# Reordered start-up and per-pair schedule, with lookup ids converted to fp32 on the scalar engine

A Trainium2 kernel in raw Bass, reviewed for correctness before it was run.

## The reference

~~~python
import numpy as np
import jax
import jax.numpy as jnp
def _softmax(x, axis=-1):
    return jax.nn.softmax(x, axis=axis)
def _gelu(x):
    return jax.nn.gelu(x, approximate=True)
def _silu(x):
    return jax.nn.silu(x)
def _sigmoid(x):
    return jax.nn.sigmoid(x)
def _layernorm(x, axis=-1, eps=1e-05):
    m = jnp.mean(x, axis=axis, keepdims=True)
    v = jnp.var(x, axis=axis, keepdims=True)
    return (x - m) / jnp.sqrt(v + eps)
def _scatter_add(tgt, idx, src, axis=0):
    return tgt.at[idx].add(src)
def _segment_sum(src, seg, n):
    return jax.ops.segment_sum(src, seg, n)
kernel_name = 'mk_dlrm_tower_d1_rec_r8_7f3dee'
def setup_inputs(seed: int=0):
    np.random.seed(seed)
    _w = jnp.asarray
    def _rec_inputs():
        import jax
        import jax.numpy as jnp
        _tk = jax.random.key(seed)
        ids = jnp.stack([jax.random.randint(jax.random.fold_in(_tk, 200 + f), (2048,), 0, v, jnp.int32) for f, v in enumerate([125000, 1000, 12500, 1000, 1000, 1250, 12500, 1250, 12500, 1000, 12500, 1000, 1250, 1250, 12500, 1250, 1250, 1000, 1000, 1250, 1250, 12500, 12500, 1250, 1250, 12500])], axis=1)
        tbl_0 = 0.05 * jax.random.normal(jax.random.fold_in(_tk, 500 + 0), (125000, 128), jnp.float32)
        tbl_1 = 0.05 * jax.random.normal(jax.random.fold_in(_tk, 500 + 1), (1000, 128), jnp.float32)
        tbl_2 = 0.05 * jax.random.normal(jax.random.fold_in(_tk, 500 + 2), (12500, 128), jnp.float32)
        tbl_3 = 0.05 * jax.random.normal(jax.random.fold_in(_tk, 500 + 3), (1000, 128), jnp.float32)
        tbl_4 = 0.05 * jax.random.normal(jax.random.fold_in(_tk, 500 + 4), (1000, 128), jnp.float32)
        tbl_5 = 0.05 * jax.random.normal(jax.random.fold_in(_tk, 500 + 5), (1250, 128), jnp.float32)
        tbl_6 = 0.05 * jax.random.normal(jax.random.fold_in(_tk, 500 + 6), (12500, 128), jnp.float32)
        tbl_7 = 0.05 * jax.random.normal(jax.random.fold_in(_tk, 500 + 7), (1250, 128), jnp.float32)
        tbl_8 = 0.05 * jax.random.normal(jax.random.fold_in(_tk, 500 + 8), (12500, 128), jnp.float32)
        tbl_9 = 0.05 * jax.random.normal(jax.random.fold_in(_tk, 500 + 9), (1000, 128), jnp.float32)
        tbl_10 = 0.05 * jax.random.normal(jax.random.fold_in(_tk, 500 + 10), (12500, 128), jnp.float32)
        tbl_11 = 0.05 * jax.random.normal(jax.random.fold_in(_tk, 500 + 11), (1000, 128), jnp.float32)
        tbl_12 = 0.05 * jax.random.normal(jax.random.fold_in(_tk, 500 + 12), (1250, 128), jnp.float32)
        tbl_13 = 0.05 * jax.random.normal(jax.random.fold_in(_tk, 500 + 13), (1250, 128), jnp.float32)
        tbl_14 = 0.05 * jax.random.normal(jax.random.fold_in(_tk, 500 + 14), (12500, 128), jnp.float32)
        tbl_15 = 0.05 * jax.random.normal(jax.random.fold_in(_tk, 500 + 15), (1250, 128), jnp.float32)
        tbl_16 = 0.05 * jax.random.normal(jax.random.fold_in(_tk, 500 + 16), (1250, 128), jnp.float32)
        tbl_17 = 0.05 * jax.random.normal(jax.random.fold_in(_tk, 500 + 17), (1000, 128), jnp.float32)
        tbl_18 = 0.05 * jax.random.normal(jax.random.fold_in(_tk, 500 + 18), (1000, 128), jnp.float32)
        tbl_19 = 0.05 * jax.random.normal(jax.random.fold_in(_tk, 500 + 19), (1250, 128), jnp.float32)
        tbl_20 = 0.05 * jax.random.normal(jax.random.fold_in(_tk, 500 + 20), (1250, 128), jnp.float32)
        tbl_21 = 0.05 * jax.random.normal(jax.random.fold_in(_tk, 500 + 21), (12500, 128), jnp.float32)
        tbl_22 = 0.05 * jax.random.normal(jax.random.fold_in(_tk, 500 + 22), (12500, 128), jnp.float32)
        tbl_23 = 0.05 * jax.random.normal(jax.random.fold_in(_tk, 500 + 23), (1250, 128), jnp.float32)
        tbl_24 = 0.05 * jax.random.normal(jax.random.fold_in(_tk, 500 + 24), (1250, 128), jnp.float32)
        tbl_25 = 0.05 * jax.random.normal(jax.random.fold_in(_tk, 500 + 25), (12500, 128), jnp.float32)
        _rk = jax.random.fold_in(_tk, 7)
        r_dense_features = -0.000292821 + 1.00034 * jax.random.normal(jax.random.fold_in(_rk, 101), (2048, 128), jnp.float32)
        W_top1 = 0.0405887 * jax.random.normal(jax.random.fold_in(_tk, 801), (607, 512), jnp.float32)
        W_top2 = 0.0441942 * jax.random.normal(jax.random.fold_in(_tk, 802), (512, 256), jnp.float32)
        W_top3 = 0.0625 * jax.random.normal(jax.random.fold_in(_tk, 803), (256, 1), jnp.float32)
        b_top1 = jnp.zeros((512,), jnp.float32)
        b_top2 = jnp.zeros((256,), jnp.float32)
        return (r_dense_features, ids, tbl_0, tbl_1, tbl_2, tbl_3, tbl_4, tbl_5, tbl_6, tbl_7, tbl_8, tbl_9, tbl_10, tbl_11, tbl_12, tbl_13, tbl_14, tbl_15, tbl_16, tbl_17, tbl_18, tbl_19, tbl_20, tbl_21, tbl_22, tbl_23, tbl_24, tbl_25, W_top1, b_top1, W_top2, b_top2, W_top3)
    r_dense_features, ids, tbl_0, tbl_1, tbl_2, tbl_3, tbl_4, tbl_5, tbl_6, tbl_7, tbl_8, tbl_9, tbl_10, tbl_11, tbl_12, tbl_13, tbl_14, tbl_15, tbl_16, tbl_17, tbl_18, tbl_19, tbl_20, tbl_21, tbl_22, tbl_23, tbl_24, tbl_25, W_top1, b_top1, W_top2, b_top2, W_top3 = _rec_inputs()
    def _L0_rec_setup():
        import jax, jax.numpy as jnp
        import numpy as np
        F = 26
        _TRIU_I, _TRIU_J = np.triu_indices(F + 1, k=1)
        key = jax.random.key(seed)
        k1, k2 = jax.random.split(key)
        B, D = (4096, 128)
        dense_features = jax.random.normal(k1, (B, D), dtype=jnp.float32)
        sparse_features = jax.random.normal(k2, (B, F, D), dtype=jnp.float32)
        return {'dense_features': dense_features, 'sparse_features': sparse_features}
    _L0_rec_all = _L0_rec_setup()
    _L0_rec_in = {k: v for k, v in _L0_rec_all.items() if k in ()}
    del _L0_rec_all
    return {'r_dense_features': r_dense_features, 'ids': ids, 'tbl_0': tbl_0, 'tbl_1': tbl_1, 'tbl_2': tbl_2, 'tbl_3': tbl_3, 'tbl_4': tbl_4, 'tbl_5': tbl_5, 'tbl_6': tbl_6, 'tbl_7': tbl_7, 'tbl_8': tbl_8, 'tbl_9': tbl_9, 'tbl_10': tbl_10, 'tbl_11': tbl_11, 'tbl_12': tbl_12, 'tbl_13': tbl_13, 'tbl_14': tbl_14, 'tbl_15': tbl_15, 'tbl_16': tbl_16, 'tbl_17': tbl_17, 'tbl_18': tbl_18, 'tbl_19': tbl_19, 'tbl_20': tbl_20, 'tbl_21': tbl_21, 'tbl_22': tbl_22, 'tbl_23': tbl_23, 'tbl_24': tbl_24, 'tbl_25': tbl_25, 'W_top1': W_top1, 'b_top1': b_top1, 'W_top2': W_top2, 'b_top2': b_top2, 'W_top3': W_top3}
def reference(r_dense_features, ids, tbl_0, tbl_1, tbl_2, tbl_3, tbl_4, tbl_5, tbl_6, tbl_7, tbl_8, tbl_9, tbl_10, tbl_11, tbl_12, tbl_13, tbl_14, tbl_15, tbl_16, tbl_17, tbl_18, tbl_19, tbl_20, tbl_21, tbl_22, tbl_23, tbl_24, tbl_25, W_top1, b_top1, W_top2, b_top2, W_top3):
    import jax
    import jax.numpy as jnp
    def _L0_rec_ref(dense_features, sparse_features):
        import jax, jax.numpy as jnp
        import numpy as np
        F = 26
        _TRIU_I, _TRIU_J = np.triu_indices(F + 1, k=1)
        combined = jnp.concatenate([dense_features[:, None, :], sparse_features], axis=1)
        interactions = jnp.einsum('bfd,bgd->bfg', combined, combined)
        interactions_flat = interactions[:, _TRIU_I, _TRIU_J]
        return jnp.concatenate([dense_features, interactions_flat], axis=1)
    e = jnp.stack([tbl_0[ids[:, 0]], tbl_1[ids[:, 1]], tbl_2[ids[:, 2]], tbl_3[ids[:, 3]], tbl_4[ids[:, 4]], tbl_5[ids[:, 5]], tbl_6[ids[:, 6]], tbl_7[ids[:, 7]], tbl_8[ids[:, 8]], tbl_9[ids[:, 9]], tbl_10[ids[:, 10]], tbl_11[ids[:, 11]], tbl_12[ids[:, 12]], tbl_13[ids[:, 13]], tbl_14[ids[:, 14]], tbl_15[ids[:, 15]], tbl_16[ids[:, 16]], tbl_17[ids[:, 17]], tbl_18[ids[:, 18]], tbl_19[ids[:, 19]], tbl_20[ids[:, 20]], tbl_21[ids[:, 21]], tbl_22[ids[:, 22]], tbl_23[ids[:, 23]], tbl_24[ids[:, 24]], tbl_25[ids[:, 25]]], axis=1)
    z = _L0_rec_ref(r_dense_features, e)
    z = z.reshape(z.shape[0], -1)
    h = jnp.concatenate([z, r_dense_features], axis=1)
    h = jnp.maximum(h @ W_top1 + b_top1, 0.0)
    h = jnp.maximum(h @ W_top2 + b_top2, 0.0)
    y = h @ W_top3
    return y
_drawn_inputs = setup_inputs
def setup_inputs(seed=0):
    import zlib
    import numpy as np
    out = dict(_drawn_inputs(seed))
    spreads = {'b_top1': (0.0, 0.1), 'b_top2': (0.0, 0.1)}
    factors = {}
    for name, (base, spread) in spreads.items():
        noise = np.random.default_rng([zlib.crc32(name.encode()), seed]).standard_normal(out[name].shape)
        drawn = base * np.exp(spread * noise) if base else spread * noise
        out[name] = jnp.asarray(drawn.astype(out[name].dtype))
    for name, factor in factors.items():
        out[name] = (out[name] * factor).astype(out[name].dtype)
    return out
~~~

## The kernel before

This version passed the check below.

~~~python
import concourse.bass as bass
from concourse import mybir
from contextlib import ExitStack
P = 128
TABLES = 26
F = TABLES + 1
HALF = F // 2
QUAD = 32
QUADS = P // QUAD
GROUP = 4
LOOKED_UP = 11
GATHERED = TABLES - LOOKED_UP
GROUPS = -(-GATHERED // GROUP)
LOOK_GROUPS = -(-LOOKED_UP // 2)
COLS = 4
COL_LOADS = -(-LOOKED_UP // COLS)
LOOK_FIRST = 3
SLOTS = 2
FLIP_BANKS = 3
MARK_SLOTS = 4
FEAT_PITCH = 28
F_PER_CHUNK = 9
CHUNKS = F // F_PER_CHUNK
CHUNK = F_PER_CHUNK * HALF
G_EXT = F + HALF
BANK = 512
def pair_index(i, j):
    return i * F - i * (i + 1) // 2 + (j - i - 1)
def feature_order(table_rows):
    by_size = sorted(range(TABLES), key=lambda t: table_rows[t])
    small = by_size[LOOKED_UP - 1::-1]
    return [t for t in range(TABLES) if t not in small] + small
def row_chunk(rows):
    return max(r for r in range(1, P + 1) if rows % r == 0)
def tower(nc, dense_columns, ids_by_sample, ids_in_pairs, row_numbers, tables, small_rows, eye, w1_pairs, w1, b1,
          w2, b2, w3, out):
    fp32, fp32r, i32 = mybir.dt.float32, mybir.dt.float32r, mybir.dt.int32
    ALU = mybir.AluOpType
    ACT = mybir.ActivationFunctionType
    batch, H1, H2 = dense_columns.shape[1], w1.shape[1], w2.shape[1]
    tiles = batch // P
    pairs = tiles // 2
    H1C, H2C = H1 // P, H2 // P
    PAIRS = F * (F - 1) // 2
    order = feature_order([t.shape[0] for t in tables])
    small = [tables[t] for t in order[GATHERED:]]
    R = [row_chunk(t.shape[0]) for t in small]
    N_CHUNKS = [t.shape[0] // r for t, r in zip(small, R)]
    MAX_CHUNKS = max(N_CHUNKS)
    FIRST_CHUNK = [sum(N_CHUNKS[:s]) for s in range(LOOKED_UP)]
    HALF_CHUNKS = -(-MAX_CHUNKS // 2)
    assert H1C == 4 and H2C == 2 and GROUPS == 4
    ctx = ExitStack()
    with ctx:
        def sb(name, shape, dt=fp32):
            return ctx.enter_context(nc.sbuf_tensor(name, shape, dt))
        def pb(name, shape):
            return ctx.enter_context(nc.psum_tensor(name, shape, fp32))
        def sem(name):
            return ctx.enter_context(nc.semaphore(name))
        idx = sb("idx", [P, tiles, TABLES], i32)
        dense_sb = sb("dense_sb", [P, 2, 2 * P])
        emb = sb("emb", [P, SLOTS, GATHERED * P])
        hi = [sb(f"hi_{s}", [P, N_CHUNKS[s], P], fp32r) for s in range(LOOKED_UP)]
        lo = [sb(f"lo_{s}", [P, N_CHUNKS[s], P], fp32r) for s in range(LOOKED_UP)]
        row_no = sb("row_no", [P, LOOKED_UP, MAX_CHUNKS])
        id_cols = sb("id_cols", [P, LOOKED_UP, 2 * P], i32)
        marks = sb("marks", [P, MARK_SLOTS, HALF_CHUNKS, 2 * P], fp32r)
        ident = sb("ident", [P, P])
        feats = sb("feats", [P, 2, P, FEAT_PITCH])
        dots = sb("dots", [P, G_EXT * QUAD])
        pair_dots = sb("pair_dots", [P, 2, F, HALF])
        xT = sb("xT", [P, CHUNKS, 2, P])
        w1p_sb = sb("w1p_sb", [P, CHUNKS, H1])
        w1d_sb = sb("w1d_sb", [P, H1])
        w2_sb = sb("w2_sb", [P, H1C, H2])
        w3_sb = sb("w3_sb", [P, H2C])
        b1_sb = sb("b1_sb", [P, H1C])
        b2_sb = sb("b2_sb", [P, H2C])
        hT = sb("hT", [P, H1C + H2C, 2 * P])
        y_sb = sb("y_sb", [1, 2, 2 * P])
        h1T, h2T = hT[:, 0:H1C, :], hT[:, H1C:H1C + H2C, :]
        IN_FEATS = 5
        whole = feats[:, :, :, :].rearrange("d u p f -> d (u p f)")
        places = [whole[:, MAX_CHUNKS * P * s:MAX_CHUNKS * P * (s + 1)].rearrange("p (c d) -> p c d", d=P)
                  for s in range(IN_FEATS)]
        places += [dots[:, :].rearrange("p (c d) -> p c d", d=P),
                   hT[:, :, :].rearrange("p c (u d) -> p (c u) d", d=P),
                   w1p_sb[:, :, :].rearrange("p c (u d) -> p (c u) d", d=P),
                   w2_sb[:, :, :].rearrange("p c (u d) -> p (c u) d", d=P)]
        PLACES = len(places)
        w1b_sb = xT[:, :, :, :].rearrange("p c u s -> p (c u s)")[:, 0:H1]
        def place(s):
            return s if s < PLACES else s - PLACES + IN_FEATS
        def waiting(s):
            return places[place(s)][:, 0:N_CHUNKS[s], :]
        flip_ps = pb("flip_ps", [P, FLIP_BANKS, GROUP, P])
        gram_ps = pb("gram_ps", [P, QUAD, QUAD])
        pairs_ps = pb("pairs_ps", [P, CHUNKS, P])
        mlp_ps = pb("mlp_ps", [P, 2, BANK])
        s_idx = [sem("first_idx_loaded"), sem("idx_loaded")]
        s_ident = sem("ident_loaded")
        s_weights = sem("weights_loaded")
        s_raw = [sem(f"raw_table_loaded_{v}") for v in range(PLACES)]
        s_rows = sem("row_numbers_loaded")
        s_cols = [sem(f"id_columns_loaded_{g}") for g in range(COL_LOADS)]
        s_emb = [[sem(f"gathered_{v}_{k}") for k in range(GROUPS)] for v in range(SLOTS)]
        s_dense = [sem(f"dense_loaded_{b}") for b in range(2)]
        s_dense_kept = sem("pairs_dense_kept")
        s_zeroed = sem("gram_psum_zeroed")
        s_hi = sem("tables_hi")
        s_lo = sem("tables_lo")
        s_marked = sem("half_tables_marked")
        s_looked = sem("half_tables_looked_up")
        s_flip = sem("groups_flipped")
        s_kept = [sem("even_tiles_groups_kept"), sem("odd_tiles_groups_kept")]
        s_found = sem("looked_up_groups_kept")
        s_gram = sem("tiles_grammed")
        s_blocks = sem("dots_transposed")
        s_unroll = sem("tiles_unrolled")
        s_pairs = sem("tiles_paired")
        s_xT = sem("tiles_in_xT")
        s_w1d = sem("w1_dense_summed")
        s_mm = sem("mlp_products")
        s_act = sem("mlp_activations")
        s_out = [sem(f"out_stored_{b}") for b in range(2)]
        block = ctx.enter_context(nc.Block())
        def features_in(k):
            return range(1 + GROUP * k, 1 + min(GROUP * (k + 1), GATHERED))
        def looked_in(k):
            return range(2 * k, min(2 * k + 2, LOOKED_UP))
        PER_PAIR = LOOK_GROUPS + 2 * GROUPS
        def turn_look(i, k):
            return k if i == 0 and k < LOOK_FIRST else GROUPS + PER_PAIR * i + k
        def turn_flip(t, k):
            if t == 0:
                return LOOK_FIRST + k
            i, even = (t - 1) // 2, (t - 1) % 2
            return GROUPS + PER_PAIR * i + LOOK_GROUPS + GROUPS * even + k
        emptied_by = {turn_look(i, k): (s_found, LOOK_GROUPS * i + k + 1)
                      for i in range(pairs) for k in range(LOOK_GROUPS)}
        emptied_by |= {turn_flip(t, k): (s_kept[t % 2], GROUPS * (t // 2) + k + 1)
                       for t in range(tiles) for k in range(GROUPS)}
        STEPS = H1C + H2C + 1
        def pace(t, n):
            if t == 0:
                return None
            i = (t - 2) // 2
            if t == 1:
                return s_looked, n + 2
            if t % 2 == 0:
                return s_looked, 2 * LOOKED_UP * i + n * 2 * LOOKED_UP // GATHERED
            flips = [(s_flip, GROUPS * (2 * i + 1) + k + 1) for k in range(GROUPS)]
            parts = [(s_mm, STEPS * (i - 1) + q + 1) for q in range(1, STEPS)] if i else []
            next_flips = [(s_flip, GROUPS * (2 * i + 2) + k + 1) for k in range(GROUPS)]
            places = flips + parts + next_flips
            return places[n * len(places) // GATHERED]
        @block.sync
        def _(sp):
            def load_columns(i, g):
                a, b = COLS * g, min(COLS * (g + 1), LOOKED_UP)
                sp.dma_start(id_cols[:, a:b, :], ids_in_pairs[i:i + 1, a:b, :].broadcast_to(
                    [P, b - a, 2 * P])).then_inc(s_cols[g], 16)
            def load_table(s):
                sp.dma_start(waiting(s), small_rows[:, FIRST_CHUNK[s]:FIRST_CHUNK[s] + N_CHUNKS[s], :]
                             ).then_inc(s_raw[place(s)], 16)
            def load_dense(i):
                sp.dma_start(dense_sb[:, i % 2, :], dense_columns[:, 2 * P * i:2 * P * (i + 1)]
                             ).then_inc(s_dense[i % 2], 16)
            def store(i):
                sp.wait_ge(s_act, STEPS * (i + 1))
                sp.dma_start(out[2 * P * i:2 * P * (i + 1), :].rearrange("p o -> o p"),
                             y_sb[:, i % 2, :]).then_inc(s_out[i % 2], 16)
            sp.dma_start(idx[:, 0, :], ids_by_sample[:, 0, :]).then_inc(s_idx[0], 16)
            load_table(0)
            load_columns(0, 0)
            sp.dma_start(row_no[:, :, :], row_numbers).then_inc(s_rows, 16)
            load_table(1)
            sp.dma_start(idx[:, 1:tiles, :], ids_by_sample[:, 1:tiles, :]).then_inc(s_idx[1], 16)
            sp.dma_start(ident[:, :], eye).then_inc(s_ident, 16)
            for s in range(2, LOOKED_UP):
                if s % COLS == 0:
                    load_columns(0, s // COLS)
                if s >= PLACES:
                    sp.wait_ge(s_lo, place(s) + 1)
                load_table(s)
            load_dense(0)
            load_dense(1)
            sp.dma_start(w1d_sb[:, :], w1[0:P, :]).then_inc(s_weights, 16)
            sp.dma_start(w1b_sb, w1[P + PAIRS:2 * P + PAIRS, :]).then_inc(s_weights, 16)
            sp.dma_start(w3_sb[:, :], w3).then_inc(s_weights, 16)
            sp.dma_start(b1_sb[:, :], b1).then_inc(s_weights, 16)
            sp.dma_start(b2_sb[:, :], b2).then_inc(s_weights, 16)
            sp.wait_ge(s_lo, LOOKED_UP)
            sp.dma_start(w2_sb[:, :, :], w2.rearrange("(c p) n -> p c n", p=P)).then_inc(s_weights, 16)
            sp.dma_start(w1p_sb[0:CHUNK, :, :], w1_pairs).then_inc(s_weights, 16)
            for i in range(1, pairs):
                for g in range(COL_LOADS):
                    sp.wait_ge(s_marked, 2 * LOOKED_UP * (i - 1) + 2 * min(COLS * (g + 1), LOOKED_UP))
                    load_columns(i, g)
                if i >= 2:
                    sp.wait_ge(s_mm, STEPS * (i - 2) + H1C)
                    load_dense(i)
                    store(i - 2)
            store(pairs - 2)
            store(pairs - 1)
            for b in range(2):
                sp.wait_ge(s_out[b], 16 * pairs // 2)
        @block.gpsimd
        def _(pool):
            for t in range(tiles):
                v = t % SLOTS
                if t < 2:
                    pool.wait_ge(s_idx[t], 16)
                for k in range(GROUPS):
                    if t >= SLOTS:
                        pool.wait_ge(s_flip, GROUPS * (t - SLOTS) + k + 1)
                    for f in features_in(k):
                        if pace(t, f - 1):
                            pool.wait_ge(*pace(t, f - 1))
                        nc.gpsimd.indirect_dma_start(
                            emb[:, v, (f - 1) * P:f * P], None, tables[order[f - 1]][:, :],
                            bass.IndirectOffsetOnAxis(ap=idx[:, t, order[f - 1]:order[f - 1] + 1], axis=0),
                        ).then_inc(s_emb[v][k], 16)
        @block.tensor
        def _(pe):
            def await_bank(m):
                if m >= FLIP_BANKS:
                    pe.wait_ge(*emptied_by[m - FLIP_BANKS])
            def flip(t, k):
                v, m = t % SLOTS, turn_flip(t, k)
                await_bank(m)
                pe.wait_ge(s_emb[v][k], 16 * len(features_in(k)) * (t // SLOTS + 1))
                for f in features_in(k):
                    last = nc.tensor.transpose(flip_ps[:, m % FLIP_BANKS, (f - 1) % GROUP, :], emb[:, v, (f - 1) * P:f * P],
                                               ident[:, :])
                last.then_inc(s_flip, 1)
            def look_up(i, k):
                m = turn_look(i, k)
                await_bank(m)
                for s in looked_in(k):
                    half = N_CHUNKS[s] // 2
                    if i == 0:
                        pe.wait_ge(s_lo, s + 1)
                    for x in range(2):
                        h = 2 * s + x
                        pe.wait_ge(s_marked, 2 * LOOKED_UP * i + h + 1)
                        for c in range(half):
                            for part in (hi, lo):
                                last = nc.tensor.matmul(
                                    flip_ps[:, m % FLIP_BANKS, 2 * (s % 2):2 * (s % 2) + 2, :],
                                    part[s][0:R[s], half * x + c, :],
                                    marks[0:R[s], h % MARK_SLOTS, c, :],
                                    start=(x == 0 and c == 0 and part is hi),
                                    stop=(x == 1 and c == half - 1 and part is lo))
                        last.then_inc(s_looked, 1)
            def gram(t, part):
                u = t % 2
                if part == 0:
                    pe.wait_ge(s_kept[u], GROUPS * (t // 2 + 1))
                    pe.wait_ge(s_found, LOOK_GROUPS * (t // 2 + 1))
                    pe.wait_ge(s_dense_kept, t // 2 + 1)
                    if t:
                        pe.wait_ge(s_blocks, 2 * t)
                for n in range(QUAD // 4 * part, QUAD // 4 * (part + 1)):
                    for j in range(QUADS):
                        row = feats[:, u, QUAD * j + n, 0:F]
                        last = nc.tensor.matmul(gram_ps[QUAD * j:QUAD * j + F, n, 0:F], row, row,
                                                start=True, stop=True)
                if part == 3:
                    last.then_inc(s_gram, 1)
            def pair_rows(t):
                pe.wait_ge(s_unroll, t + 1)
                if t:
                    pe.wait_ge(s_xT, t)
                rows = pair_dots[:, t % 2, :, :].rearrange("p f k -> p (f k)")
                for c in range(CHUNKS):
                    last = nc.tensor.transpose(pairs_ps[0:CHUNK, c, :], rows[:, CHUNK * c:CHUNK * (c + 1)],
                                               ident[:, :])
                last.then_inc(s_pairs, 1)
            def layer(i, q):
                bank = mlp_ps[:, q % 2, 0:2 * P]
                if q != 1 and (i or q):
                    pe.wait_ge(s_act, STEPS * i + max(q - 1, 0))
                if q < H1C:
                    for c in range(CHUNKS):
                        nc.tensor.matmul(bank, w1p_sb[0:CHUNK, c, q * P:(q + 1) * P],
                                         xT[0:CHUNK, c, :, :], start=(c == 0), stop=False)
                    last = nc.tensor.matmul(bank, w1d_sb[:, q * P:(q + 1) * P],
                                            dense_sb[:, i % 2, :], start=False, stop=True)
                else:
                    for c in range(H1C):
                        if q == H1C:
                            pe.wait_ge(s_act, STEPS * i + c + 1)
                        last = nc.tensor.matmul(bank, w2_sb[:, c, (q - H1C) * P:(q - H1C + 1) * P],
                                                h1T[:, c, :], start=(c == 0), stop=(c == H1C - 1))
                last.then_inc(s_mm, 1)
            def first_layer(i, chunks=range(H1C)):
                for q in chunks:
                    if q == 0:
                        pe.wait_ge(s_xT, 2 * i + 2)
                    layer(i, q)
            def second_layer(i):
                for q in range(H2C):
                    layer(i, H1C + q)
            def third_layer(i):
                for c in range(H2C):
                    pe.wait_ge(s_act, STEPS * i + H1C + c + 1)
                    last = nc.tensor.matmul(mlp_ps[0:1, 0, 0:2 * P], w3_sb[:, c:c + 1], h2T[:, c, :],
                                            start=(c == 0), stop=(c == H2C - 1))
                last.then_inc(s_mm, 1)
            def looking_up(i, groups=range(LOOK_GROUPS)):
                for k in groups:
                    look_up(i, k)
                    if i and k == 1:
                        pair_rows(2 * i - 1)
            def weave(t):
                for part in range(4):
                    gram(t, part)
                    flip(t + 1, part)
            def layers(i):
                first_layer(i - 1, range(1, 3))
                pair_rows(2 * i)
                first_layer(i - 1, range(3, H1C))
                second_layer(i - 1)
                third_layer(i - 1)
            pe.wait_ge(s_ident, 16)
            pe.wait_ge(s_zeroed, 1)
            looking_up(0, range(LOOK_FIRST))
            for k in range(GROUPS):
                flip(0, k)
            looking_up(0, range(LOOK_FIRST, LOOK_GROUPS))
            weave(0)
            pair_rows(0)
            weave(1)
            pe.wait_ge(s_weights, 16 * 7)
            pe.wait_ge(s_w1d, 1)
            last = pairs - 1
            for i in range(1, pairs):
                looking_up(i)
                first_layer(i - 1, range(0, 1))
                weave(2 * i)
                if i < last:
                    layers(i)
                    weave(2 * i + 1)
            first_layer(last - 1, range(1, 2))
            gram(tiles - 1, 0)
            first_layer(last - 1, range(2, 3))
            gram(tiles - 1, 1)
            pair_rows(tiles - 2)
            gram(tiles - 1, 2)
            gram(tiles - 1, 3)
            first_layer(last - 1, range(3, H1C))
            second_layer(last - 1)
            pair_rows(tiles - 1)
            third_layer(last - 1)
            first_layer(last)
            second_layer(last)
            third_layer(last)
        def keep_flipped(engine, copy, t, k):
            u, m, n = t % 2, turn_flip(t, k), len(features_in(k))
            engine.wait_ge(s_flip, GROUPS * t + k + 1)
            copy(feats[:, u, :, 1 + GROUP * k:1 + GROUP * k + n],
                 flip_ps[:, m % FLIP_BANKS, 0:n, :].rearrange("d f p -> d p f")).then_inc(s_kept[u], 1)
        @block.vector
        def _(dve):
            def lay_out(t):
                dve.wait_ge(s_gram, t + 1)
                if t:
                    dve.wait_ge(s_unroll, t)
                for g0, n in ((0, F), (F, HALF)):
                    nc.vector.transpose(
                        dots[:, g0 * QUAD:(g0 + n) * QUAD].rearrange("p (g f) -> p g f", f=QUAD),
                        gram_ps[:, :, 0:n].rearrange("p n g -> p g n")).then_inc(s_blocks, 1)
                dve.wait_ge(s_blocks, 2 * (t + 1))
                if t >= 2:
                    dve.wait_ge(s_pairs, t - 1)
                src = bass.AP(tensor=dots, offset=QUAD, ap=[[G_EXT * QUAD, P], [QUAD + 1, F], [QUAD, HALF]])
                nc.vector.tensor_copy(pair_dots[:, t % 2, :, :], src).then_inc(s_unroll, 1)
            def mark(i, h):
                s, x = h // 2, h % 2
                half = N_CHUNKS[s] // 2
                if h % (2 * COLS) == 0:
                    dve.wait_ge(s_cols[s // COLS], 16 * (i + 1))
                g = 2 * LOOKED_UP * i + h
                if g >= MARK_SLOTS:
                    dve.wait_ge(s_looked, g - MARK_SLOTS + 1)
                for c in range(half):
                    last = nc.vector.tensor_scalar(
                        marks[0:R[s], h % MARK_SLOTS, c, :], id_cols[0:R[s], s, :],
                        row_no[0:R[s], s, half * x + c:half * x + c + 1], None, ALU.is_equal)
                last.then_inc(s_marked, 1)
            def split_lo(s):
                dve.wait_ge(s_hi, s + 1)
                nc.vector.tensor_tensor(lo[s][0:R[s], :, :], waiting(s)[0:R[s], :, :], hi[s][0:R[s], :, :].bitcast(fp32),
                                        ALU.subtract).then_inc(s_lo, 1)
            def mark_table(i, s):
                if i == 0:
                    split_lo(s)
                mark(i, 2 * s)
                mark(i, 2 * s + 1)
            nc.vector.memset(gram_ps[:, :, :], 0.0).then_inc(s_zeroed, 1)
            dve.wait_ge(s_rows, 16)
            mark_table(0, 0)
            mark_table(0, 1)
            for i in range(pairs):
                if i:
                    lay_out(2 * i - 1)
                for s in range(2, LOOKED_UP):
                    mark_table(i, s)
                if i == 0:
                    dve.wait_ge(s_weights, 16 * 7)
                    nc.vector.tensor_tensor(w1d_sb[:, :], w1d_sb[:, :], w1b_sb, ALU.add).then_inc(s_w1d, 1)
                lay_out(2 * i)
                if i + 1 < pairs:
                    mark_table(i + 1, 0)
                    mark_table(i + 1, 1)
            lay_out(tiles - 1)
        @block.scalar
        def _(act):
            def keep(t, k):
                keep_flipped(act, nc.scalar.copy, t, k)
            def keep_looked(i, k):
                m, f, n = turn_look(i, k), 1 + GATHERED + 2 * k, len(looked_in(k))
                act.wait_ge(s_looked, 2 * (LOOKED_UP * i + looked_in(k)[-1] + 1))
                nc.scalar.copy(feats[:, :, :, f:f + n].rearrange("d u p f -> d f u p"),
                               flip_ps[:, m % FLIP_BANKS, 0:2 * n, :].rearrange("d (f u) p -> d f u p", u=2)
                               ).then_inc(s_found, 1)
            def keep_dense(i):
                act.wait_ge(s_dense[i % 2], 16 * (i // 2 + 1))
                if i:
                    act.wait_ge(s_gram, 2 * i)
                nc.scalar.copy(feats[:, :, :, 0], dense_sb[:, i % 2, :].rearrange(
                    "d (u p) -> d u p", u=2)).then_inc(s_dense_kept, 1)
            def keep_pairs(t):
                if t >= 2:
                    act.wait_ge(s_mm, STEPS * (t // 2 - 1) + H1C)
                act.wait_ge(s_pairs, t + 1)
                nc.scalar.copy(xT[0:CHUNK, :, t % 2, :], pairs_ps[0:CHUNK, :, :]).then_inc(s_xT, 1)
            def activate(i, chunks):
                for q in chunks:
                    act.wait_ge(s_mm, STEPS * i + q + 1)
                    h, b, c = (h1T, b1_sb, q) if q < H1C else (h2T, b2_sb, q - H1C)
                    nc.scalar.activation(h[:, c, :], mlp_ps[:, q % 2, 0:2 * P], ACT.Relu,
                                         bias=b[:, c:c + 1]).then_inc(s_act, 1)
            def keep_y(i):
                act.wait_ge(s_mm, STEPS * (i + 1))
                if i >= 2:
                    act.wait_ge(s_out[i % 2], 16 * (i // 2))
                nc.scalar.copy(y_sb[:, i % 2, :], mlp_ps[0:1, 0, 0:2 * P]).then_inc(s_act, 1)
            SECOND_LAYER = range(H1C, H1C + H2C)
            for s in range(LOOKED_UP):
                act.wait_ge(s_raw[place(s)], 16 * (1 if s < PLACES else 2))
                nc.scalar.copy(hi[s][0:R[s], :, :], waiting(s)[0:R[s], :, :]).then_inc(s_hi, 1)
                if s == IN_FEATS + 1:
                    act.wait_ge(s_lo, IN_FEATS)
                    keep_looked(0, 0)
                if s == IN_FEATS + 3:
                    keep_looked(0, 1)
            keep_looked(0, 2)
            keep_dense(0)
            for k in range(GROUPS):
                keep(0, k)
            for k in range(LOOK_FIRST, LOOK_GROUPS):
                keep_looked(0, k)
            for i in range(pairs):
                if i:
                    keep_looked(i, 0)
                    keep_dense(i)
                    keep_looked(i, 1)
                    keep_pairs(2 * i - 1)
                    for k in range(2, LOOK_GROUPS):
                        keep_looked(i, k)
                    if i == 1:
                        act.wait_ge(s_weights, 16 * 7)
                    activate(i - 1, range(0, 1))
                for k in range(GROUPS):
                    keep(2 * i + 1, k)
                if i:
                    activate(i - 1, range(1, 3))
                keep_pairs(2 * i)
                if i:
                    activate(i - 1, range(3, H1C))
                    activate(i - 1, SECOND_LAYER)
                if i < pairs - 1:
                    if i:
                        keep_y(i - 1)
                    for k in range(GROUPS):
                        keep(2 * i + 2, k)
            keep_pairs(tiles - 1)
            keep_y(pairs - 2)
            activate(pairs - 1, range(H1C))
            activate(pairs - 1, SECOND_LAYER)
            keep_y(pairs - 1)
def kernel(**inputs):
    import numpy as np
    import concourse.bacc as bacc
    from concourse.bass_utils import run_bass_kernel_spmd
    nc = bacc.Bacc("TRN2", target_bir_lowering=False, num_devices=1)
    arrays = {}
    def dram(name, a):
        a = np.ascontiguousarray(a)
        arrays[name] = a
        return nc.dram_tensor(name, a.shape, mybir.dt.from_np(a.dtype), kind="ExternalInput").ap()
    dense = np.asarray(inputs["r_dense_features"])
    ids_a = np.asarray(inputs["ids"])
    tables = [dram(f"tbl_{f}", inputs[f"tbl_{f}"]) for f in range(TABLES)]
    order = feature_order([t.shape[0] for t in tables])
    small = order[GATHERED:]
    tiles = dense.shape[0] // P
    ids_by_sample = dram("ids_by_sample", ids_a.reshape(tiles, P, TABLES).transpose(1, 0, 2))
    ids_in_pairs = ids_a[:, small].reshape(tiles // 2, 2 * P, LOOKED_UP).transpose(0, 2, 1)
    n_chunks = np.array([tables[t].shape[0] // row_chunk(tables[t].shape[0]) for t in small])
    chunk = np.arange(n_chunks.max())
    row_numbers = (np.arange(P)[:, None, None] * n_chunks[:, None] + chunk).astype(np.float32)
    w1 = np.asarray(inputs["W_top1"])
    place = [0] + [t + 1 for t in order]
    rows = np.empty((F_PER_CHUNK, HALF, CHUNKS), np.int64)
    for f in range(F):
        for k in range(1, HALF + 1):
            i, j = sorted((place[f], place[(f + k) % F]))
            rows[f % F_PER_CHUNK, k - 1, f // F_PER_CHUNK] = P + pair_index(i, j)
    w1_pairs = w1[rows.reshape(CHUNK, CHUNKS)]
    small_rows = np.zeros((P, n_chunks.sum(), P), np.float32)
    for s, t in enumerate(small):
        rows_of = np.asarray(inputs[f"tbl_{t}"]).reshape(-1, n_chunks[s], P)
        small_rows[0:len(rows_of), n_chunks[:s].sum():n_chunks[:s + 1].sum(), :] = rows_of
    def columns(a):
        return np.asarray(a).reshape(-1, P).T
    out = nc.dram_tensor("out_y", (dense.shape[0], 1), mybir.dt.float32, kind="ExternalOutput").ap()
    tower(nc, dram("dense_columns", dense.T), ids_by_sample, dram("ids_in_pairs", ids_in_pairs), dram("row_numbers", row_numbers), tables,
          dram("small_rows", small_rows), dram("eye", np.eye(P, dtype=np.float32)), dram("w1_pairs", w1_pairs),
          dram("w1", w1), dram("b1", columns(inputs["b_top1"])), dram("w2", inputs["W_top2"]),
          dram("b2", columns(inputs["b_top2"])), dram("w3", columns(inputs["W_top3"])), out)
    r = run_bass_kernel_spmd(nc, [arrays], core_ids=[0])
    return r.results[0]["out_y"]
~~~

## The change

The lookup ids are turned into fp32 once per column group by a scalar-engine copy in place, so the vector engine's `is_equal` marks compare fp32 with fp32. The bank turns of `flip_ps` come from an explicit list, so tile 2's flips can sit inside the second pair's lookups and MLP layers can be woven finely between grams and flips. Dense columns and the two W1 dense parts load earlier under their own semaphore, and the gathers for the first four tiles are no longer paced. The aim is a fuller start-up and fewer stalls in each pair, with the arithmetic unchanged.

~~~diff
--- before.py
+++ after.py
@@ -100,10 +100,12 @@
         mlp_ps = pb("mlp_ps", [P, 2, BANK])
         s_idx = [sem("first_idx_loaded"), sem("idx_loaded")]
         s_ident = sem("ident_loaded")
         s_weights = sem("weights_loaded")
+        s_w1_parts = sem("w1_dense_parts_loaded")
         s_raw = [sem(f"raw_table_loaded_{v}") for v in range(PLACES)]
         s_rows = sem("row_numbers_loaded")
+        s_numbers = sem("id_columns_made_fp32")
         s_cols = [sem(f"id_columns_loaded_{g}") for g in range(COL_LOADS)]
         s_emb = [[sem(f"gathered_{v}_{k}") for k in range(GROUPS)] for v in range(SLOTS)]
         s_dense = [sem(f"dense_loaded_{b}") for b in range(2)]
         s_dense_kept = sem("pairs_dense_kept")
@@ -126,42 +128,47 @@
         s_out = [sem(f"out_stored_{b}") for b in range(2)]
         block = ctx.enter_context(nc.Block())
         def features_in(k):
             return range(1 + GROUP * k, 1 + min(GROUP * (k + 1), GATHERED))
+        def columns_in(g):
+            return slice(COLS * g, min(COLS * (g + 1), LOOKED_UP))
         def looked_in(k):
             return range(2 * k, min(2 * k + 2, LOOKED_UP))
-        PER_PAIR = LOOK_GROUPS + 2 * GROUPS
+        turns = []
+        for i in range(pairs):
+            early = LOOK_FIRST
+            turns += [("look", i, k) for k in range(early)]
+            turns += [("flip", 2 * i, k) for k in range(GROUPS)] if i < 2 else []
+            turns += [("look", i, k) for k in range(early, LOOK_GROUPS)]
+            turns += [("flip", 2 * i + 1, k) for k in range(GROUPS)]
+            turns += [("flip", 2 * i + 2, k) for k in range(GROUPS)] if 1 <= i < pairs - 1 else []
+        turn_of = {what: m for m, what in enumerate(turns)}
         def turn_look(i, k):
-            return k if i == 0 and k < LOOK_FIRST else GROUPS + PER_PAIR * i + k
+            return turn_of["look", i, k]
         def turn_flip(t, k):
-            if t == 0:
-                return LOOK_FIRST + k
-            i, even = (t - 1) // 2, (t - 1) % 2
-            return GROUPS + PER_PAIR * i + LOOK_GROUPS + GROUPS * even + k
+            return turn_of["flip", t, k]
         emptied_by = {turn_look(i, k): (s_found, LOOK_GROUPS * i + k + 1)
                       for i in range(pairs) for k in range(LOOK_GROUPS)}
         emptied_by |= {turn_flip(t, k): (s_kept[t % 2], GROUPS * (t // 2) + k + 1)
                        for t in range(tiles) for k in range(GROUPS)}
         STEPS = H1C + H2C + 1
         def pace(t, n):
-            if t == 0:
+            i = (t - 2) // 2
+            if t < 4:
                 return None
-            i = (t - 2) // 2
-            if t == 1:
-                return s_looked, n + 2
             if t % 2 == 0:
                 return s_looked, 2 * LOOKED_UP * i + n * 2 * LOOKED_UP // GATHERED
             flips = [(s_flip, GROUPS * (2 * i + 1) + k + 1) for k in range(GROUPS)]
-            parts = [(s_mm, STEPS * (i - 1) + q + 1) for q in range(1, STEPS)] if i else []
+            parts = [(s_mm, STEPS * (i - 1) + q + 1) for q in range(1, STEPS)]
             next_flips = [(s_flip, GROUPS * (2 * i + 2) + k + 1) for k in range(GROUPS)]
             places = flips + parts + next_flips
             return places[n * len(places) // GATHERED]
         @block.sync
         def _(sp):
             def load_columns(i, g):
-                a, b = COLS * g, min(COLS * (g + 1), LOOKED_UP)
-                sp.dma_start(id_cols[:, a:b, :], ids_in_pairs[i:i + 1, a:b, :].broadcast_to(
-                    [P, b - a, 2 * P])).then_inc(s_cols[g], 16)
+                of = columns_in(g)
+                sp.dma_start(id_cols[:, of, :], ids_in_pairs[i:i + 1, of, :].broadcast_to(
+                    [P, of.stop - of.start, 2 * P])).then_inc(s_cols[g], 16)
             def load_table(s):
                 sp.dma_start(waiting(s), small_rows[:, FIRST_CHUNK[s]:FIRST_CHUNK[s] + N_CHUNKS[s], :]
                              ).then_inc(s_raw[place(s)], 16)
             def load_dense(i):
@@ -171,33 +178,34 @@
                 sp.wait_ge(s_act, STEPS * (i + 1))
                 sp.dma_start(out[2 * P * i:2 * P * (i + 1), :].rearrange("p o -> o p"),
                              y_sb[:, i % 2, :]).then_inc(s_out[i % 2], 16)
             sp.dma_start(idx[:, 0, :], ids_by_sample[:, 0, :]).then_inc(s_idx[0], 16)
+            load_columns(0, 0)
             load_table(0)
-            load_columns(0, 0)
             sp.dma_start(row_no[:, :, :], row_numbers).then_inc(s_rows, 16)
             load_table(1)
             sp.dma_start(idx[:, 1:tiles, :], ids_by_sample[:, 1:tiles, :]).then_inc(s_idx[1], 16)
             sp.dma_start(ident[:, :], eye).then_inc(s_ident, 16)
             for s in range(2, LOOKED_UP):
                 if s % COLS == 0:
                     load_columns(0, s // COLS)
+                if s == PLACES:
+                    load_dense(0)
+                    load_dense(1)
+                    sp.dma_start(w1d_sb[:, :], w1[0:P, :]).then_inc(s_w1_parts, 16)
+                    sp.dma_start(w1b_sb, w1[P + PAIRS:2 * P + PAIRS, :]).then_inc(s_w1_parts, 16)
                 if s >= PLACES:
                     sp.wait_ge(s_lo, place(s) + 1)
                 load_table(s)
-            load_dense(0)
-            load_dense(1)
-            sp.dma_start(w1d_sb[:, :], w1[0:P, :]).then_inc(s_weights, 16)
-            sp.dma_start(w1b_sb, w1[P + PAIRS:2 * P + PAIRS, :]).then_inc(s_weights, 16)
             sp.dma_start(w3_sb[:, :], w3).then_inc(s_weights, 16)
             sp.dma_start(b1_sb[:, :], b1).then_inc(s_weights, 16)
             sp.dma_start(b2_sb[:, :], b2).then_inc(s_weights, 16)
             sp.wait_ge(s_lo, LOOKED_UP)
             sp.dma_start(w2_sb[:, :, :], w2.rearrange("(c p) n -> p c n", p=P)).then_inc(s_weights, 16)
             sp.dma_start(w1p_sb[0:CHUNK, :, :], w1_pairs).then_inc(s_weights, 16)
             for i in range(1, pairs):
                 for g in range(COL_LOADS):
-                    sp.wait_ge(s_marked, 2 * LOOKED_UP * (i - 1) + 2 * min(COLS * (g + 1), LOOKED_UP))
+                    sp.wait_ge(s_marked, 2 * LOOKED_UP * (i - 1) + 2 * columns_in(g).stop)
                     load_columns(i, g)
                 if i >= 2:
                     sp.wait_ge(s_mm, STEPS * (i - 2) + H1C)
                     load_dense(i)
@@ -299,10 +307,10 @@
                 for q in chunks:
                     if q == 0:
                         pe.wait_ge(s_xT, 2 * i + 2)
                     layer(i, q)
-            def second_layer(i):
-                for q in range(H2C):
+            def second_layer(i, chunks=range(H2C)):
+                for q in chunks:
                     layer(i, H1C + q)
             def third_layer(i):
                 for c in range(H2C):
                     pe.wait_ge(s_act, STEPS * i + H1C + c + 1)
@@ -313,45 +321,52 @@
                 for k in groups:
                     look_up(i, k)
                     if i and k == 1:
                         pair_rows(2 * i - 1)
-            def weave(t):
-                for part in range(4):
+            def weave(t, parts):
+                for part in parts:
                     gram(t, part)
                     flip(t + 1, part)
-            def layers(i):
-                first_layer(i - 1, range(1, 3))
-                pair_rows(2 * i)
-                first_layer(i - 1, range(3, H1C))
-                second_layer(i - 1)
-                third_layer(i - 1)
-            pe.wait_ge(s_ident, 16)
+            FIRST, SECOND = range(2), range(2, 4)
             pe.wait_ge(s_zeroed, 1)
-            looking_up(0, range(LOOK_FIRST))
-            for k in range(GROUPS):
-                flip(0, k)
-            looking_up(0, range(LOOK_FIRST, LOOK_GROUPS))
-            weave(0)
-            pair_rows(0)
-            weave(1)
-            pe.wait_ge(s_weights, 16 * 7)
+            for i in range(2):
+                looking_up(i, range(LOOK_FIRST))
+                if i == 0:
+                    pe.wait_ge(s_ident, 16)
+                for k in range(GROUPS):
+                    flip(2 * i, k)
+                looking_up(i, range(LOOK_FIRST, LOOK_GROUPS))
+                if i == 0:
+                    weave(0, range(4))
+                    for part in range(4):
+                        gram(1, part)
+                    pair_rows(0)
+            pe.wait_ge(s_weights, 16 * 5)
             pe.wait_ge(s_w1d, 1)
             last = pairs - 1
             for i in range(1, pairs):
-                looking_up(i)
+                if i >= 2:
+                    looking_up(i)
                 first_layer(i - 1, range(0, 1))
-                weave(2 * i)
+                weave(2 * i, FIRST)
+                first_layer(i - 1, range(1, 2))
+                weave(2 * i, SECOND)
                 if i < last:
-                    layers(i)
-                    weave(2 * i + 1)
-            first_layer(last - 1, range(1, 2))
+                    first_layer(i - 1, range(2, 3))
+                    pair_rows(2 * i)
+                    first_layer(i - 1, range(3, H1C))
+                    second_layer(i - 1, range(0, 1))
+                    weave(2 * i + 1, FIRST)
+                    second_layer(i - 1, range(1, 2))
+                    weave(2 * i + 1, SECOND)
+                    third_layer(i - 1)
+            first_layer(last - 1, range(2, 3))
             gram(tiles - 1, 0)
-            first_layer(last - 1, range(2, 3))
             gram(tiles - 1, 1)
             pair_rows(tiles - 2)
+            first_layer(last - 1, range(3, H1C))
             gram(tiles - 1, 2)
             gram(tiles - 1, 3)
-            first_layer(last - 1, range(3, H1C))
             second_layer(last - 1)
             pair_rows(tiles - 1)
             third_layer(last - 1)
             first_layer(last)
@@ -380,38 +395,39 @@
             def mark(i, h):
                 s, x = h // 2, h % 2
                 half = N_CHUNKS[s] // 2
                 if h % (2 * COLS) == 0:
-                    dve.wait_ge(s_cols[s // COLS], 16 * (i + 1))
+                    dve.wait_ge(s_numbers, COL_LOADS * i + s // COLS + 1)
                 g = 2 * LOOKED_UP * i + h
                 if g >= MARK_SLOTS:
                     dve.wait_ge(s_looked, g - MARK_SLOTS + 1)
                 for c in range(half):
                     last = nc.vector.tensor_scalar(
-                        marks[0:R[s], h % MARK_SLOTS, c, :], id_cols[0:R[s], s, :],
+                        marks[0:R[s], h % MARK_SLOTS, c, :], id_cols[0:R[s], s, :].bitcast(fp32),
                         row_no[0:R[s], s, half * x + c:half * x + c + 1], None, ALU.is_equal)
                 last.then_inc(s_marked, 1)
             def split_lo(s):
                 dve.wait_ge(s_hi, s + 1)
                 nc.vector.tensor_tensor(lo[s][0:R[s], :, :], waiting(s)[0:R[s], :, :], hi[s][0:R[s], :, :].bitcast(fp32),
                                         ALU.subtract).then_inc(s_lo, 1)
             def mark_table(i, s):
-                if i == 0:
-                    split_lo(s)
                 mark(i, 2 * s)
                 mark(i, 2 * s + 1)
             nc.vector.memset(gram_ps[:, :, :], 0.0).then_inc(s_zeroed, 1)
-            dve.wait_ge(s_rows, 16)
-            mark_table(0, 0)
-            mark_table(0, 1)
-            for i in range(pairs):
-                if i:
-                    lay_out(2 * i - 1)
+            for s in range(LOOKED_UP):
+                split_lo(s)
+                if s == 0:
+                    dve.wait_ge(s_rows, 16)
+                mark_table(0, s)
+            mark_table(1, 0)
+            mark_table(1, 1)
+            dve.wait_ge(s_w1_parts, 16 * 2)
+            nc.vector.tensor_tensor(w1d_sb[:, :], w1d_sb[:, :], w1b_sb, ALU.add).then_inc(s_w1d, 1)
+            lay_out(0)
+            for i in range(1, pairs):
+                lay_out(2 * i - 1)
                 for s in range(2, LOOKED_UP):
                     mark_table(i, s)
-                if i == 0:
-                    dve.wait_ge(s_weights, 16 * 7)
-                    nc.vector.tensor_tensor(w1d_sb[:, :], w1d_sb[:, :], w1b_sb, ALU.add).then_inc(s_w1d, 1)
                 lay_out(2 * i)
                 if i + 1 < pairs:
                     mark_table(i + 1, 0)
                     mark_table(i + 1, 1)
@@ -425,8 +441,12 @@
                 act.wait_ge(s_looked, 2 * (LOOKED_UP * i + looked_in(k)[-1] + 1))
                 nc.scalar.copy(feats[:, :, :, f:f + n].rearrange("d u p f -> d f u p"),
                                flip_ps[:, m % FLIP_BANKS, 0:2 * n, :].rearrange("d (f u) p -> d f u p", u=2)
                                ).then_inc(s_found, 1)
+            def make_numbers(i, g):
+                act.wait_ge(s_cols[g], 16 * (i + 1))
+                of = columns_in(g)
+                nc.scalar.copy(id_cols[:, of, :].bitcast(fp32), id_cols[:, of, :]).then_inc(s_numbers, 1)
             def keep_dense(i):
                 act.wait_ge(s_dense[i % 2], 16 * (i // 2 + 1))
                 if i:
                     act.wait_ge(s_gram, 2 * i)
@@ -447,10 +467,21 @@
                 act.wait_ge(s_mm, STEPS * (i + 1))
                 if i >= 2:
                     act.wait_ge(s_out[i % 2], 16 * (i // 2))
                 nc.scalar.copy(y_sb[:, i % 2, :], mlp_ps[0:1, 0, 0:2 * P]).then_inc(s_act, 1)
-            SECOND_LAYER = range(H1C, H1C + H2C)
+            def keep_lookups(i, groups):
+                for k in groups:
+                    keep_looked(i, k)
+                    if i and k == 0:
+                        keep_dense(i)
+                    if i and k == 1:
+                        keep_pairs(2 * i - 1)
+            def keep_all(t, groups=range(GROUPS)):
+                for k in groups:
+                    keep(t, k)
             for s in range(LOOKED_UP):
+                if s % COLS == 0:
+                    make_numbers(0, s // COLS)
                 act.wait_ge(s_raw[place(s)], 16 * (1 if s < PLACES else 2))
                 nc.scalar.copy(hi[s][0:R[s], :, :], waiting(s)[0:R[s], :, :]).then_inc(s_hi, 1)
                 if s == IN_FEATS + 1:
                     act.wait_ge(s_lo, IN_FEATS)
@@ -458,40 +489,42 @@
                 if s == IN_FEATS + 3:
                     keep_looked(0, 1)
             keep_looked(0, 2)
             keep_dense(0)
-            for k in range(GROUPS):
-                keep(0, k)
-            for k in range(LOOK_FIRST, LOOK_GROUPS):
-                keep_looked(0, k)
-            for i in range(pairs):
-                if i:
-                    keep_looked(i, 0)
-                    keep_dense(i)
-                    keep_looked(i, 1)
-                    keep_pairs(2 * i - 1)
-                    for k in range(2, LOOK_GROUPS):
-                        keep_looked(i, k)
-                    if i == 1:
-                        act.wait_ge(s_weights, 16 * 7)
-                    activate(i - 1, range(0, 1))
-                for k in range(GROUPS):
-                    keep(2 * i + 1, k)
-                if i:
-                    activate(i - 1, range(1, 3))
+            keep_all(0)
+            keep_lookups(0, range(LOOK_FIRST, LOOK_GROUPS))
+            make_numbers(1, 0)
+            keep_all(1)
+            make_numbers(1, 1)
+            make_numbers(1, 2)
+            keep_pairs(0)
+            keep_lookups(1, range(LOOK_FIRST))
+            keep_all(2)
+            keep_lookups(1, range(LOOK_FIRST, LOOK_GROUPS))
+            act.wait_ge(s_weights, 16 * 5)
+            for i in range(1, pairs):
+                if i >= 2:
+                    keep_lookups(i, range(LOOK_GROUPS))
+                activate(i - 1, range(0, 1))
+                keep_all(2 * i + 1, range(2))
+                activate(i - 1, range(1, 2))
+                keep_all(2 * i + 1, range(2, GROUPS))
+                if i + 1 < pairs:
+                    make_numbers(i + 1, 0)
+                activate(i - 1, range(2, 3))
                 keep_pairs(2 * i)
-                if i:
-                    activate(i - 1, range(3, H1C))
-                    activate(i - 1, SECOND_LAYER)
-                if i < pairs - 1:
-                    if i:
-                        keep_y(i - 1)
-                    for k in range(GROUPS):
-                        keep(2 * i + 2, k)
+                activate(i - 1, range(3, H1C + 1))
+                if i + 1 < pairs:
+                    make_numbers(i + 1, 1)
+                    keep_all(2 * i + 2, range(2))
+                    activate(i - 1, range(H1C + 1, H1C + H2C))
+                    keep_all(2 * i + 2, range(2, GROUPS))
+                    keep_y(i - 1)
+                    make_numbers(i + 1, 2)
+            activate(pairs - 2, range(H1C + 1, H1C + H2C))
             keep_pairs(tiles - 1)
             keep_y(pairs - 2)
-            activate(pairs - 1, range(H1C))
-            activate(pairs - 1, SECOND_LAYER)
+            activate(pairs - 1, range(H1C + H2C))
             keep_y(pairs - 1)
 def kernel(**inputs):
     import numpy as np
     import concourse.bacc as bacc
~~~

## The check

The check is the build for the chip, then a run in the instruction-level simulator with its race detector on. The run must end, and the outputs must be finite and agree with the reference within bounds. The ways it can end:

A. it passes
B. a data race: two accesses to the same memory (SBUF, PSUM or DRAM) that nothing orders, a PSUM bank conflict among them
C. a semaphore race: a wait that different increments can meet, or an increment or clear that is not ordered with a wait and can change what the wait sees
D. deadlock or hang: instructions wait on each other for ever, whether the build finds the cycle, the simulator stops, or the run times out
E. NaN or inf turns up in an output or on the way
F. wrong values: finite, but they differ from the reference by more than the check allows
G. a read of memory that was never written or still holds another tile's data, or an access out of bounds
H. the build refuses the kernel: no space, an operand or instruction that the hardware rules do not allow, or a check of the builder such as low-precision accumulation
I. the chip stops the program with an error

## The review, before the run

Numbers used: 16 tiles, 8 pairs, 22 half tables per pair, `STEPS` = 7, `PLACES` = 9.

**Least trusted: reuse of `marks` from pair 0 to pair 1.** The slot is `h % MARK_SLOTS`, but the wait uses `g = 2 * LOOKED_UP * i + h`. Since 22 mod 4 = 2, the two disagree across pairs.
- `mark(1, 0)` writes slot 0, last used by h=20, while its own wait is only `s_looked` >= 19.
- Before the change, `lay_out(0)` came first and its gram wait covered this. Now `mark_table(1, 0)` runs ahead of `lay_out(0)`.
- The new wait closes the gap. `mark(1, 0)` waits for `s_numbers` >= 4, which is `make_numbers(1, 0)`. ACT issues that after `keep_looked(0, 5)`, which waits for `s_looked` >= 22. All pair-0 reads are therefore ordered first.
- For later pairs, `lay_out(2 * i)` still precedes `mark_table(i + 1, 0)`, and every lookup of pair i precedes `gram(2i)`.

**`id_cols` in place.** The order is DMA, `s_cols[g]`, ACT copy, `s_numbers`, DVE marks, `s_marked`, next DMA.
- ACT issues (i,0), (i,1), (i,2) in order, matching `COL_LOADS * i + s // COLS + 1`.
- Reloads wait for 8, 16 or 22 marks of the previous pair.
- Ids stay below 1250, so fp32 is exact. Source and destination elements are both 4 bytes, at equal addresses.

**Bank turns.** The list gives look(0,0–2) 0–2, flip(0) 3–6, look(0,3–5) 7–9, flip(1) 10–13, look(1,0–2) 14–16, flip(2) 17–20, look(1,3–5) 21–23, flip(3) 24–27, flip(4) 28–31, then look(2). PE issues in this order and ACT empties in this order. Tile 15 ends the list.

**Start-up cycles.**
- DVE at h=16 needs `s_looked` >= 13, so PE must pass flip(0), whose third group needs `keep_looked(0, 2)` after ACT's table loop.
- ACT's last two tables need only `s_lo` >= 6 and 7, which DVE reaches earlier. No cycle.
- `mark_table(1, ...)` needs `load_columns(1, 0)`, which needs `s_lo` >= 11 and `s_marked` >= 8. Both are already met.

**Steady state.**
- `gram(2i+1)` needs `lay_out(2i)`, which needs only `gram(2i)` and old `s_pairs`.
- `keep_pairs(2i)` needs layer 3, which needs only `s_act` 7(i-1)+2.
- `layer` q=4 needs four activations; ACT reaches the fourth after `keep_pairs(2i)`.
- SP blocks on `store(i-2)`, satisfied by `keep_y(i-2)` in ACT's previous iteration.
- The tail order on PE and ACT agrees through `keep_y(7)`.

**Gather pacing.** Tiles 0 and 1 still wait on `s_idx`, and tiles 2 and 3 on the `s_flip` slot guard. Tile 5's last place is `s_flip` >= 20, and it also waits for `s_mm` >= 7; both precede flip(5). The index reaches at most 14*14//15 = 13 of 14 places.

**MLP banks and activations.** `s_mm` and `s_act` keep seven steps per pair in order. Layer q>=2 waits for the previous user of its bank. Layer (i,1) follows layer (i,0), which waited for all of the previous pair. The Trainium skill's PSUM page requires engines to be kept apart by bank and quadrant; these waits do that.

**`feats`.** Pair-1 lookups wait for `s_looked` >= 26, after both grams of pair 0. Tile-2 keeps follow flip(2), also after those grams. `keep_dense` waits for `s_gram`.

**Weights.** `s_w1_parts` totals 32 and `s_weights` totals 80; every waiter uses the full count. `w1b_sb` in `xT` is read before `lay_out(0)`, hence before `keep_pairs(0)` writes there. Tables parked in `w1p_sb` and `w2_sb` are released by `s_lo` >= 11.

**Build.** `bitcast` is already used on slices. The remaining doubt is the int32 input to `nc.scalar.copy`, an ordinary converting copy.

**Numerics.** Products and accumulation groups are unchanged.

Chances: A 88, B 4, C 1, D 3, E 0.5, F 1, G 0.5, H 2, I 0.
Forecast: A.

## The result

The version passed the check. It also gave the right result on a Trainium2 chip.

## An earlier try

An earlier version of this change failed with a data race:

~~~text
RaceCondition: Single-core race (core 0)
READ(xT) without proper synchronization with prior op WRITE(xT) which is Activation instruction #33, but this READ is only synchronized with Activation instructions through #30.
Prior Instruction I-6918 : ACT TensorCopy wait:S[tiles_paired]>=1 out=[dt.float32@xT_set:[[768, 117], [256, 3], [1, 128]]] in=[dt.float32@pairs_ps_set:[[384, 117], [1, 384]]]  update:S[tiles_in_xT]++1
Current Instruction I-5929 : DVE TensorTensor wait:S[weights_loaded]>=112 out=[dt.float32@w1d_sb_set:[[512, 128], [1, 512]]] in=[dt.float32@w1d_sb_set:[[512, 128], [1, 512]], dt.float32@xT_set:[[768, 128], [1, 512]]] op=AluOpType.add  update:S[w1_dense_summed]++1
~~~

From that version to this one:

~~~diff
--- before.py
+++ after.py
@@ -101,6 +101,7 @@
         s_idx = [sem("first_idx_loaded"), sem("idx_loaded")]
         s_ident = sem("ident_loaded")
         s_weights = sem("weights_loaded")
+        s_w1_parts = sem("w1_dense_parts_loaded")
         s_raw = [sem(f"raw_table_loaded_{v}") for v in range(PLACES)]
         s_rows = sem("row_numbers_loaded")
         s_numbers = sem("id_columns_made_fp32")
@@ -187,13 +188,14 @@
             for s in range(2, LOOKED_UP):
                 if s % COLS == 0:
                     load_columns(0, s // COLS)
+                if s == PLACES:
+                    load_dense(0)
+                    load_dense(1)
+                    sp.dma_start(w1d_sb[:, :], w1[0:P, :]).then_inc(s_w1_parts, 16)
+                    sp.dma_start(w1b_sb, w1[P + PAIRS:2 * P + PAIRS, :]).then_inc(s_w1_parts, 16)
                 if s >= PLACES:
                     sp.wait_ge(s_lo, place(s) + 1)
                 load_table(s)
-            load_dense(0)
-            load_dense(1)
-            sp.dma_start(w1d_sb[:, :], w1[0:P, :]).then_inc(s_weights, 16)
-            sp.dma_start(w1b_sb, w1[P + PAIRS:2 * P + PAIRS, :]).then_inc(s_weights, 16)
             sp.dma_start(w3_sb[:, :], w3).then_inc(s_weights, 16)
             sp.dma_start(b1_sb[:, :], b1).then_inc(s_weights, 16)
             sp.dma_start(b2_sb[:, :], b2).then_inc(s_weights, 16)
@@ -338,7 +340,7 @@
                     for part in range(4):
                         gram(1, part)
                     pair_rows(0)
-            pe.wait_ge(s_weights, 16 * 7)
+            pe.wait_ge(s_weights, 16 * 5)
             pe.wait_ge(s_w1d, 1)
             last = pairs - 1
             for i in range(1, pairs):
@@ -418,13 +420,11 @@
                 mark_table(0, s)
             mark_table(1, 0)
             mark_table(1, 1)
+            dve.wait_ge(s_w1_parts, 16 * 2)
+            nc.vector.tensor_tensor(w1d_sb[:, :], w1d_sb[:, :], w1b_sb, ALU.add).then_inc(s_w1d, 1)
             lay_out(0)
-            lay_out(1)
-            dve.wait_ge(s_weights, 16 * 7)
-            nc.vector.tensor_tensor(w1d_sb[:, :], w1d_sb[:, :], w1b_sb, ALU.add).then_inc(s_w1d, 1)
             for i in range(1, pairs):
-                if i >= 2:
-                    lay_out(2 * i - 1)
+                lay_out(2 * i - 1)
                 for s in range(2, LOOKED_UP):
                     mark_table(i, s)
                 lay_out(2 * i)
@@ -500,7 +500,7 @@
             keep_lookups(1, range(LOOK_FIRST))
             keep_all(2)
             keep_lookups(1, range(LOOK_FIRST, LOOK_GROUPS))
-            act.wait_ge(s_weights, 16 * 7)
+            act.wait_ge(s_weights, 16 * 5)
             for i in range(1, pairs):
                 if i >= 2:
                     keep_lookups(i, range(LOOK_GROUPS))
~~~

## Which parts matter

Each of these was run through the same check:

- the change without its part at lines 154 to 176 (from `parts = [(s_mm, STEPS * (i - 1) + q + 1) for q in range(1, STEPS)] if `) of the kernel before: passed the check
- the change without its part at lines 184 to 199 (from `if s >= PLACES:`) of the kernel before: deadlocked ("DeadlockException: Deadlock detected! / simulate(): machine quiescent with 46 timeline(s) still parked — deadlock: /   core 0 I-1527: parked on DeviceAcquire { device: Engine { engine: PE, component: WAIT_STAGE }, role: OTHER, parts: DeviceParts { mask: 65535, mode: 0 } }")
- the change without its part at lines 403 to 493 (from `dve.wait_ge(s_rows, 16)`) of the kernel before: deadlocked ("DeadlockException: Deadlock detected! / simulate(): machine quiescent with 17 timeline(s) still parked — deadlock: /   core 0 I-1118: parked on SemWait { wait: SyncWait { sync_type: semaphore, id: 132, ant_name: Some("tables_lo"), wait_mode: sem_ge_imm, wait_value: Some(1), wait_reg: None }, receive_overhead_ns: 12 }")

## Why

**The second W1 part, parked in `xT`.** `w1b_sb` is the first 512 columns of `xT`, and `keep_pairs(0)` writes `xT`. The chain that lets it write is:
- `lay_out(0)` increments `s_unroll`.
- `pair_rows(0)` waits with `pe.wait_ge(s_unroll, t + 1)` and increments `s_pairs`.
- ACT waits with `act.wait_ge(s_pairs, t + 1)`, then copies into `xT`.

No step of this chain waits for `s_w1d`, so the DVE add has to come before `lay_out(0)`. The earlier try ran `lay_out(0)` and `lay_out(1)` first and the add afterwards. Its report names exactly this pair: the ACT copy with `wait:S[tiles_paired]>=1` and the DVE add that reads `xT`. Had the copy landed first, the add would have summed pair features in place of part of the weights (the copy covers 117 partitions and columns 0 to 127 and 256 to 383 of the 512).

The final version puts `dve.wait_ge(s_w1_parts, 16 * 2)` and the add in front of `lay_out(0)`. The separate semaphore makes that wait depend on only the two loads the add needs. Whether the add could have moved while still waiting on all seven weight loads was not run.

**The split of the weight counts.** SP now gives 32 to `s_w1_parts` and 80 to `s_weights`, and the waits ask for the same. With the SP part left out, both loads still increment `s_weights`, so nothing increments `s_w1_parts`. DVE's wait stands after `mark_table(1, 1)` and before `lay_out(0)`, so `lay_out(0)` never runs. PE's `gram(1, 0)` waits for `s_blocks` >= 2, which only `lay_out(0)` supplies. The run deadlocked. Its printed line names a PE wait stage and no semaphore, so this chain comes from the code.

**New producers for `s_lo` and `s_numbers`.** `split_lo` left `mark_table` and is now called in the DVE start-up loop. `mark` now waits for `s_numbers`, which only `make_numbers` increments. With lines 403 to 493 left out, both sets of calls are missing. PE's first lookup meets `pe.wait_ge(s_lo, s + 1)` with s = 0, and the run reports `tables_lo` with value 1. DVE, at `mark(0, 0)`, has no source for `s_numbers` either.

**`marks` slots across pairs.** The slot follows `h % MARK_SLOTS`, the wait follows `g`, and 22 halves per pair is not a multiple of 4.
- For h = 0 of pair 1 the last reader of the slot is half 20 of pair 0, which needs `s_looked` >= 21. The wait asks for 19.
- For h = 1 the need is 22 and the wait asks for 20. For h = 2 and 3 the wait is more than enough.

In the kernel before, `lay_out(0)` stood in between. Now the cover is `s_numbers` >= 4: `make_numbers(1, 0)` follows `keep_lookups(0, range(LOOK_FIRST, LOOK_GROUPS))`, whose last copy waits for `s_looked` >= 22. Placing `make_numbers(1, 0)` earlier on ACT would remove this cover (not run).

**`id_cols` in place.** Load, ACT copy, marks and the next load are chained by `s_cols`, `s_numbers` and `s_marked`. ACT issues the three groups of each pair in order, so `COL_LOADS * i + s // COLS + 1` names the right copy.

**Bank turns.** `turns` lists the groups in the order in which PE fills them and ACT empties them, including flip(2) at 17 to 20. With an order that differed from PE's, `await_bank` could wait for a group that was not the last one put in that bank (not run).

**Not settled.** Without lines 154 to 176 the check still passed, so the swapped first loads, the helper slices in `load_columns` and the dropped `if i else []` there are not needed to pass it. The two deadlocks show that producers and waits belong together. They do not test the `marks` cover, the turn list or the finer weave one at a time.

## On a chip

A simulator pass leaves open whether the chip performs the new in-place int32-to-fp32 copy as modelled and whether its timings uncover an order that the detector did not see. The right result on a Trainium2 chip answers this for the run made; beyond that, nothing shown settles it.

## The review in hindsight

The forecast was right. The step nearest to the real danger was "`w1b_sb` in `xT` is read before `lay_out(0)`, hence before `keep_pairs(0)` writes there." That is the very place where the earlier try raced, and the placement of the add is what removed the race. The review gave it one sentence and skipped the links through `s_unroll`, `pair_rows(0)` and `s_pairs`, though the conclusion stands.

The `marks` step was also sound. It noticed that 22 is not a multiple of 4, put the need against `s_looked` >= 19, and found the replacement order in `make_numbers(1, 0)` behind `keep_looked(0, 5)`. The start-up trace placed `s_looked` >= 13 and the two late tables correctly, and the run ended without a deadlock.

One weakness is ranking: "Least trusted" went to `marks`, while the aliased `xT` region was listed under weights, next to the counts.

## What to carry to other kernels

When a schedule is reordered, list every buffer that is borrowed as another's staging space, and follow the semaphore chain from the step that releases its next writer; the borrower's last read must be complete before that step lets the writer go, and a wait must order it where the two are on different engines. When a wait is narrowed to a new semaphore, check that the increments moved with it, since a wait left without its producer deadlocks. If a slot index and its wait count use different periods, work out the need at the wrap, and find which line covers the shortfall after the move.
